# A change to a kernel

A Trainium2 kernel in raw Bass. Each change is traced through the code before it is run; then its result is given, and at the end why.

## The inputs

From the reference program:

~~~python
kernel_name = 'mk_seq_preln_d1_jaxref_r8_2db59b'
_drawn_inputs = setup_inputs
def setup_inputs(seed: int=0):
    np.random.seed(seed)
    _w = jnp.asarray
    def _L0_attn_setup():
        import jax, jax.numpy as jnp
        import numpy as np
        EMBED_DIM = 128
        key = jax.random.key(seed)
        ks = jax.random.split(key, 9)
        B, S, D = (4, 512, EMBED_DIM)
        s = 1.0 / np.sqrt(D)
        inp = {'x': jax.random.normal(ks[0], (B, S, D), dtype=jnp.float32)}
        names = ['q', 'k', 'v', 'out']
        for i, n in enumerate(names):
            inp[f'w_{n}'] = jax.random.uniform(ks[1 + 2 * i], (D, D), jnp.float32, -s, s)
            inp[f'b_{n}'] = jax.random.uniform(ks[2 + 2 * i], (D,), jnp.float32, -s, s)
        return inp
    _L0_attn_in = _L0_attn_setup()
    def _L0_ffn_setup():
        import jax, jax.numpy as jnp
        import numpy as np
        B, S, H, I, E = (2, 512, 128, 64, 8)
        key = jax.random.key(seed)
        ks = jax.random.split(key, 5)
        scale_h = 1.0 / np.sqrt(H)
        scale_i = 1.0 / np.sqrt(I)
        return {'hidden_states': jax.random.normal(ks[0], (B, S, H), dtype=jnp.float32), 'gate_w': jax.random.normal(ks[1], (E, H), dtype=jnp.float32) * scale_h, 'w_gate': jax.random.normal(ks[2], (E, I, H), dtype=jnp.float32) * scale_h, 'w_up': jax.random.normal(ks[3], (E, I, H), dtype=jnp.float32) * scale_h, 'w_down': jax.random.normal(ks[4], (E, H, I), dtype=jnp.float32) * scale_i}
    _L0_ffn_in = _L0_ffn_setup()
    _d = {'L0_attn_x': _L0_attn_in['x'], 'L0_attn_w_q': _L0_attn_in['w_q'], 'L0_attn_b_q': _L0_attn_in['b_q'], 'L0_attn_w_k': _L0_attn_in['w_k'], 'L0_attn_b_k': _L0_attn_in['b_k'], 'L0_attn_w_v': _L0_attn_in['w_v'], 'L0_attn_b_v': _L0_attn_in['b_v'], 'L0_attn_w_out': _L0_attn_in['w_out'], 'L0_attn_b_out': _L0_attn_in['b_out'], 'L0_ffn_gate_w': _L0_ffn_in['gate_w'], 'L0_ffn_w_gate': _L0_ffn_in['w_gate'], 'L0_ffn_w_up': _L0_ffn_in['w_up'], 'L0_ffn_w_down': _L0_ffn_in['w_down']}
    _x0 = _d['L0_attn_x']
    _d['L0_attn_x'] = jax.random.normal(jax.random.fold_in(jax.random.key(seed), 1), (8, 256, 128), dtype=_x0.dtype)
    del _x0
    return _d
def setup_inputs(seed=0):
    import zlib
    import numpy as np
    out = dict(_drawn_inputs(seed))
    spreads = {}
    factors = {'L0_attn_b_q': 4.869, 'L0_attn_b_k': 8.0}
    for name, (base, spread) in spreads.items():
        noise = np.random.default_rng([zlib.crc32(name.encode()), seed]).standard_normal(out[name].shape)
        drawn = base * np.exp(spread * noise) if base else spread * noise
        out[name] = jnp.asarray(drawn.astype(out[name].dtype))
    for name, factor in factors.items():
        out[name] = (out[name] * factor).astype(out[name].dtype)
    return out
~~~

## The kernel

This version passes the check below. Parts that the changes do not touch are left out, as marked.

~~~python
from contextlib import ExitStack
import concourse.bass as bass
from concourse import mybir
F32 = mybir.dt.float32
F32R = mybir.dt.float32r
BF16 = mybir.dt.bfloat16
ALU = mybir.AluOpType
ACT = mybir.ActivationFunctionType
AX_X = mybir.AxisListType.X
P = 128
D = 128
BATCHES, SEQ = 8, 256
EXPERTS, HIDDEN = 8, 64
BT = SEQ // P
TILES = BATCHES * BT
CHUNKS = EXPERTS * HIDDEN // P
PER_CHUNK = P // HIDDEN
SCALE = float(D) ** -0.5
EPS = 1e-5
PENALTY = -1e30
LOOPED = 3
AHEAD = 2 * BT
PAIRS = (BATCHES - LOOPED) // 2
WQ, WK, WV, WOT, BQ, BK, BV = 0, D, 2 * D, 3 * D, 4 * D, 4 * D + 1, 4 * D + 2
ATTN_COLS = 4 * D + 3
def layer_kernel(nc, x, attn_w, bo, gate_up_t, down_t, router_t, out):
    with ExitStack() as ctx:
        def sb(name, shape, dt=F32):
            return ctx.enter_context(nc.sbuf_tensor(name, shape, dt))
        def bank(name):
            return ctx.enter_context(nc.psum_tensor(name, [P, 512], F32))
        def sem(name):
            return ctx.enter_context(nc.semaphore(name))
# ... lines 34 to 37 left out
        attn_sb = sb("attn_sb", [P, ATTN_COLS])
# ... lines 39 to 44 left out
        ident = sb("ident", [P, P])
# ... lines 46 to 53 left out
        m_sb = sb("m_sb", [P, D])
        q_bias = sb("q_bias", [P, 1])
# ... lines 56 to 62 left out
        xn = sb("xn", [P, 2, BT, D])
        xn_t = sb("xn_t", [P, 2, SEQ])
# ... lines 65 to 79 left out
        xm_t = sb("xm_t", [P, 2, SEQ])
# ... lines 81 to 88 left out
        xs = sb("xs", [P, 2, BT, D])
        xs_hi = sb("xs_hi", [P, 2, SEQ], F32R)
        xs_lo = sb("xs_lo", [P, 2, SEQ], F32R)
        unrouted_t = sb("unrouted_t", [EXPERTS, 2, SEQ], BF16)
        hid_t = sb("hid_t", [P, 2, CHUNKS, SEQ])
        tanh_g = sb("tanh_g", [P, 2, SEQ])
        silu2 = sb("silu2", [P, 2, SEQ])
        turn_bank = bank("turn_bank")
        query_bank = bank("query_bank")
        score_bank = bank("score_bank")
        probs_bank = bank("probs_bank")
        attn_bank = bank("attn_bank")
        gate_up_banks = (bank("gate_up_even"), bank("gate_up_odd"))
        down_bank = bank("down_bank")
        wide_banks = (*gate_up_banks, score_bank, probs_bank)
        x_first_in, x_rest_in = sem("x_first_in"), sem("x_rest_in")
        attn_in, bo_in, gate_up_in, down_in, router_in = (
            sem("attn_in"), sem("bo_in"), sem("gate_up_in"), sem("down_in"), sem("router_in"))
        out_stored = sem("out_stored")
        filled, wide_set = sem("filled"), sem("wide_set")
        ident_set, penalty_set, prefer_set = sem("ident_set"), sem("penalty_set"), sem("prefer_set")
        m_multiplied, vo_w_multiplied, bias_multiplied = (
            sem("m_multiplied"), sem("vo_w_multiplied"), sem("bias_multiplied"))
        m_ready, vo_w_ready, bias_ready = sem("m_ready"), sem("vo_w_ready"), sem("bias_ready")
        split_hi, split_ready = sem("split_hi"), sem("split_ready")
        stats1_done, mv1_done, var1_done, rstd1_done, shift1_done = (
            sem("stats1_done"), sem("mv1_done"), sem("var1_done"), sem("rstd1_done"), sem("shift1_done"))
        xn_done, xn_turned, xn_t_ready = sem("xn_done"), sem("xn_turned"), sem("xn_t_ready")
        q_multiplied, q_ready = sem("q_multiplied"), sem("q_ready")
        vo_multiplied, vo_ready = sem("vo_multiplied"), sem("vo_ready")
# ... lines 119 to 122 left out
        attended, x_mid_done = sem("attended"), sem("x_mid_done")
        stats2_done, mv2_done, var2_done, rstd2_done, xm_done = (
            sem("stats2_done"), sem("mv2_done"), sem("var2_done"), sem("rstd2_done"), sem("xm_done"))
        xm_turned, xm_t_ready = sem("xm_turned"), sem("xm_t_ready")
        logits_done, top_done, top_exp_done = sem("logits_done"), sem("top_done"), sem("top_exp_done")
        is_top_done, ranked_done, first_done, unrouted_done = (
            sem("is_top_done"), sem("ranked_done"), sem("first_done"), sem("unrouted_done"))
        exp_top1_done, route_w_done = sem("exp_top1_done"), sem("route_w_done")
        unrouted_turned, unrouted_t_ready = sem("unrouted_turned"), sem("unrouted_t_ready")
        xs_done, xs_turned, xs_hi_ready, xs_lo_ready = (
            sem("xs_done"), sem("xs_turned"), sem("xs_hi_ready"), sem("xs_lo_ready"))
        gate_up_done, tanh_done, silu_done, hid_done = (
            sem("gate_up_done"), sem("tanh_done"), sem("silu_done"), sem("hid_done"))
# ... lines 136 to 138 left out
        def batch_tiles(buffer, b):
            return buffer[:, bass.ds(b * BT, BT), :]
        def tile_of(buffer, b, t):
            return buffer[:, bass.ds(b * BT + t, 1), :].rearrange("p a d -> p (a d)")
        def cols(t, width=P):
            return slice(t * width, (t + 1) * width)
        block = ctx.enter_context(nc.Block())
        @block.sync
        def _(sp):
            sp.dma_start(x_all[:, 0:AHEAD, :], x_dram[:, 0:AHEAD, :]).then_inc(x_first_in, 16)
            sp.dma_start(x_all[:, AHEAD:TILES, :], x_dram[:, AHEAD:TILES, :]).then_inc(x_rest_in, 16)
            sp.dma_start(down_w[:, :, :], down_t.rearrange("(c p) d -> p c d", p=P)).then_inc(down_in, 16)
            with sp.Fori(0, BATCHES) as h:
                sp.wait_ge(y_done, h + 1)
                sp.dma_start(batch_tiles(out_dram, h), batch_tiles(y_all, h)).then_inc(out_stored, 16)
            sp.wait_ge(out_stored, 16 * BATCHES)
        @block.gpsimd
        def _(pool):
            nc.gpsimd.memset(ident[:, :], 0.0).then_inc(ident_set, 1)
            pool.wait_ge(ident_set, 1)
            nc.gpsimd.affine_select(out=ident[:, :], in_=ident[:, :], compare_op=ALU.not_equal, fill=1.0,
                                    base=0, pattern=[[-1, P]], channel_multiplier=1).then_inc(ident_set, 1)
            def inverse_std1(lo, hi, step):
                pool.wait_ge(mv1_done, hi)
                nc.gpsimd.tensor_tensor(rstd1[:, lo:hi], mv1[:, lo:hi, 1], eps[:, lo:hi], ALU.add
                                        ).then_inc(var1_done, 1)
                pool.wait_ge(var1_done, step)
                nc.gpsimd.tensor_tensor(rstd1[:, lo:hi], rstd1[:, lo:hi], half_neg[:, lo:hi], ALU.pow
                                        ).then_inc(rstd1_done, 1)
            def inverse_std2(j, p):
                pool.wait_ge(mv2_done, j + 1)
                nc.gpsimd.tensor_tensor(var2[:, p, :], mv2[:, p, :, 1], eps[:, 0:BT], ALU.add
                                        ).then_inc(var2_done, 1)
                pool.wait_ge(var2_done, j + 1)
                nc.gpsimd.tensor_tensor(rstd2[:, p, :], var2[:, p, :], half_neg[:, 0:BT], ALU.pow
                                        ).then_inc(rstd2_done, 1)
            def add_bias(i):
                bias = out_bias[:, :].rearrange("p (a d) -> p a d", a=1).broadcast_to([P, BT, D])
                nc.gpsimd.tensor_tensor(batch_tiles(x_bias, i), batch_tiles(x_all, i), bias, ALU.add
                                        ).then_inc(x_bias_ready, 1)
# ... lines 179 to 186 left out
            nc.gpsimd.iota(prefer[:, :, :], pattern=[[0, BT], [-1, EXPERTS]], base=EXPERTS,
                           channel_multiplier=0, allow_small_or_imprecise_dtypes=True).then_inc(prefer_set, 1)
            inverse_std1(AHEAD, LOOPED * BT, 2)
            inverse_std1(LOOPED * BT, TILES, 3)
# ... lines 191 to 206 left out
        def _(act):
            act.dma_start(attn_sb[:, :], attn_w).then_inc(attn_in, 16)
            act.dma_start(bo_row[:, :], bo).then_inc(bo_in, 16)
            act.dma_start(gate_up[:, :, :, :], gate_up_t.rearrange("d (a c p) -> d a c p", a=2, p=P)
                          ).then_inc(gate_up_in, 16)
            act.dma_start(router_w[:, :], router_t).then_inc(router_in, 16)
            nc.scalar.preload_act_table(ACT.Exp)
            def keep_vo_product():
                product = gate_up_banks[1]
                act.wait_ge(vo_w_multiplied, 1)
                nc.scalar.activation(vo_sb[:, 0:D], product[:, 0:D], ACT.Copy)
                nc.scalar.activation(vo_sb[:, D:D + 1], product[:, D:D + 1], ACT.Copy, scale=SCALE
                                     ).then_inc(vo_w_ready, 1)
            def keep_biases():
                products = gate_up_banks[0]
                act.wait_ge(bias_multiplied, 1)
                nc.scalar.activation(qk_bias[:, :], products[:, D:D + 1], ACT.Copy, scale=SCALE)
                nc.scalar.activation(out_bias[:, :], products[:, 0:D], ACT.Copy).then_inc(bias_ready, 1)
            def normalise1(i, p):
                for t in range(BT):
                    tile = bass.ds(i * BT + t, 1)
                    last = nc.scalar.activation(xn[:, p, t, :], tile_of(x_all, i, t), ACT.Identity,
                                                scale=rstd1[:, tile], bias=shift1[:, tile])
                last.then_inc(xn_done, 1)
            def keep_xn(i, p, source=turn_bank):
                act.wait_ge(xn_turned, i + 1)
                nc.scalar.activation(xn_t[:, p, :], source[:, 0:SEQ], ACT.Copy).then_inc(xn_t_ready, 1)
            def keep_q(i, p, source=query_bank):
                act.wait_ge(q_multiplied, i + 1)
                nc.scalar.activation(q_t[:, p, :], source[:, 0:SEQ], ACT.Identity, scale=SCALE,
                                     bias=q_bias[:, 0:1]).then_inc(q_ready, 1)
            def keep_vo(i, p, source=probs_bank):
                act.wait_ge(vo_multiplied, i + 1)
                nc.scalar.activation(vo[:, p, :, :],
                                     source[:, 0:BT * (D + 1)].rearrange("p (t n) -> p t n", t=BT),
                                     ACT.Copy).then_inc(vo_ready, 1)
            def exponents(i, p, source=score_bank):
                act.wait_ge(bias_done, i + 1)
                for t in range(BT):
                    last = nc.scalar.activation(probs[:, p, t, :], source[:, cols(t, SEQ)], ACT.Exp,
                                                bias=exp_bias[:, p, t:t + 1], accum_out=row_sum[:, p, t:t + 1])
                last.then_inc(exp_done, 1)
            def keep_probs(i, p, source=probs_bank):
                act.wait_ge(probs_turned, i + 1)
                nc.scalar.activation(probs_t[:, p, :, :], source[:, :].rearrange("p (j i) -> p j i", j=BT),
                                     ACT.Copy).then_inc(probs_t_ready, 1)
            def keep_xm(j, p):
                act.wait_ge(xm_turned, j + 1)
                nc.scalar.activation(xm_t[:, p, :], turn_bank[:, 0:SEQ], ACT.Copy).then_inc(xm_t_ready, 1)
            def exp_of_top(j, p):
                act.wait_ge(top_done, j + 1)
                nc.scalar.activation(exp_top[:, p, :], top[:, p, :], ACT.Exp, scale=-1.0).then_inc(top_exp_done, 1)
            def weigh_xm(j, p):
                act.wait_ge(route_w_done, j + 1)
                for t in range(BT):
                    last = nc.scalar.activation(xs[:, p, t, :], xm[:, p, t, :], ACT.Copy,
                                                scale=route_w[:, p, t:t + 1])
                last.then_inc(xs_done, 1)
            def keep_unrouted(j, p):
                act.wait_ge(unrouted_turned, j + 1)
                nc.scalar.activation(unrouted_t[:, p, :], query_bank[0:EXPERTS, 0:SEQ], ACT.Copy
                                     ).then_inc(unrouted_t_ready, 1)
            def round_xs(j, p):
                act.wait_ge(xs_turned, j + 1)
                nc.scalar.activation(xs_hi[:, p, :], turn_bank[:, 0:SEQ], ACT.Copy).then_inc(xs_hi_ready, 1)
            def tanh_of_gate(h, c, banks=gate_up_banks):
                act.wait_ge(gate_up_done, CHUNKS * h + c + 1)
                if c >= 2:
                    act.wait_ge(silu_done, CHUNKS * h + c - 1)
                nc.scalar.activation(tanh_g[:, c % 2, :], banks[c % len(banks)][:, 0:SEQ], ACT.Tanh, scale=0.5
                                     ).then_inc(tanh_done, 1)
            def round_weights():
                act.wait_ge(gate_up_in, 16)
                nc.scalar.activation(gate_up_hi[:, :, :, :], gate_up[:, :, :, :], ACT.Copy).then_inc(split_hi, 1)
            even_bank, odd_bank = gate_up_banks
            keep_xn(0, 0)
            act.wait_ge(shift1_done, 1)
            act.wait_ge(xn_done, 1)
            normalise1(1, 1)
            keep_vo_product()
            keep_xn(1, 1, attn_bank)
            keep_q(0, 0)
            act.wait_ge(shift1_done, 2)
            normalise1(2, 0)
            keep_vo(0, 0)
            keep_q(1, 1, turn_bank)
            keep_biases()
            keep_vo(1, 1, attn_bank)
            keep_xn(2, 0, even_bank)
            keep_q(2, 0, odd_bank)
            exponents(0, 0)
            keep_probs(0, 0)
            exponents(1, 1, down_bank)
            keep_probs(1, 1, query_bank)
            keep_vo(2, 0, turn_bank)
            act.wait_ge(shift1_done, 3)
            normalise1(3, 1)
            exponents(2, 0, even_bank)
            round_weights()
            keep_probs(2, 0, odd_bank)
            keep_xm(0, 0)
            exp_of_top(0, 0)
            weigh_xm(0, 0)
            keep_unrouted(0, 0)
            round_xs(0, 0)
            def one_pass(i, j, h, a, p):
                keep_xm(j, a)
                tanh_of_gate(h, 0)
                keep_xn(i, a)
                exp_of_top(j, a)
                tanh_of_gate(h, 1)
                keep_q(i, a)
                keep_vo(i, a)
                weigh_xm(j, a)
                tanh_of_gate(h, 2)
                exponents(i, a)
                tanh_of_gate(h, 3)
                keep_unrouted(j, a)
                round_xs(j, a)
                keep_probs(i, a)
            with act.Fori(0, PAIRS) as pair:
                for p in range(2):
# ... lines 329 to 332 left out
            for j, h in ((6, 5), (7, 6)):
                keep_xm(j, j % 2)
                tanh_of_gate(h, 0, wide_banks)
                exp_of_top(j, j % 2)
                tanh_of_gate(h, 1, wide_banks)
# ... lines 338 to 345 left out
        def _(dve):
# ... lines 347 to 349 left out
            def statistics1(lo, hi):
                for t in range(lo, hi):
                    nc.vector.bn_stats(stats1[:, t, :], x_all[:, t, :]).then_inc(stats1_done, 1)
                for t in range(lo, hi):
                    dve.wait_ge(stats1_done, t + 1)
                    nc.vector.bn_aggr(mv1[:, t, :], stats1[:, t, :]).then_inc(mv1_done, 1)
            def mean_shift(lo, hi, step):
                dve.wait_ge(rstd1_done, step)
                nc.vector.scalar_tensor_tensor(out=shift1[:, lo:hi], in0=mv1[:, lo:hi, 0], scalar=-1.0,
                                               in1=rstd1[:, lo:hi], op0=ALU.mult, op1=ALU.mult
                                               ).then_inc(shift1_done, 1)
            def row_shift(i, p):
                dve.wait_ge(vo_ready, i + 1)
                nc.vector.tensor_scalar(shift[:, p, :], vo[:, p, :, D], qk_bias[:, 0:1], None, ALU.add
                                        ).then_inc(shift_done, 1)
            def row_maxima(i, p, source=score_bank):
                dve.wait_ge(scored, i + 1)
                nc.vector.tensor_reduce(neg_max[:, p, :], source[:, :].rearrange("p (t j) -> p t j", t=BT),
                                        AX_X, ALU.max, negate=True).then_inc(max_done, 1)
                dve.wait_ge(shift_done, i + 1)
                dve.wait_ge(max_done, i + 1)
                nc.vector.tensor_tensor(neg_max_less[:, p, :], neg_max[:, p, :], shift[:, p, :], ALU.subtract
                                        ).then_inc(less_done, 1)
                dve.wait_ge(less_done, i + 1)
                nc.vector.tensor_tensor(exp_bias[:, p, :], neg_max_less[:, p, :], shift[:, p, :], ALU.add
                                        ).then_inc(bias_done, 1)
            def row_inverse(i, p):
                dve.wait_ge(exp_done, i + 1)
                nc.vector.reciprocal(row_inv[:, p, :], row_sum[:, p, :]).then_inc(row_inv_done, 1)
            def add_attention(i, p, source=attn_bank):
                dve.wait_ge(x_bias_ready, i + 1)
                dve.wait_ge(row_inv_done, i + 1)
                dve.wait_ge(attended, i + 1)
                for t in range(BT):
                    last = nc.vector.scalar_tensor_tensor(
                        out=tile_of(x_mid, i, t), in0=source[:, cols(t)], scalar=row_inv[:, p, t:t + 1],
                        in1=tile_of(x_bias, i, t), op0=ALU.mult, op1=ALU.add)
                last.then_inc(x_mid_done, 1)
            def carry_wait():
                nc.vector.memset(scratch[:, :], 0.0)
            def statistics2(j, p):
                dve.wait_ge(x_mid_done, j + 1)
                carry_wait()
                for t in range(BT):
                    last = nc.vector.bn_stats(stats2[:, p, t, :], tile_of(x_mid, j, t))
                last.then_inc(stats2_done, 1)
            def moments2(j, p):
                dve.wait_ge(stats2_done, j + 1)
                carry_wait()
                for t in range(BT):
                    last = nc.vector.bn_aggr(mv2[:, p, t, :], stats2[:, p, t, :])
                last.then_inc(mv2_done, 1)
            def normalise1(i, p):
                for t in range(BT):
                    last = nc.vector.tensor_scalar(xn[:, p, t, :], x_all[:, i * BT + t, :],
                                                   mv1[:, i * BT + t, 0:1], rstd1[:, i * BT + t:i * BT + t + 1],
                                                   ALU.subtract, ALU.mult)
                last.then_inc(xn_done, 1)
            def normalise2(j, p):
                dve.wait_ge(rstd2_done, j + 1)
                for t in range(BT):
                    last = nc.vector.tensor_scalar(xm[:, p, t, :], tile_of(x_mid, j, t), mv2[:, p, t, 0:1],
                                                   rstd2[:, p, t:t + 1], ALU.subtract, ALU.mult)
                last.then_inc(xm_done, 1)
            def route(j, p):
                logits = query_bank[:, 0:BT * EXPERTS].rearrange("p (t e) -> p t e", t=BT)
                def spread(v):
                    return v[:, p, :].rearrange("p (t a) -> p t a", a=1).broadcast_to([P, BT, EXPERTS])
                dve.wait_ge(logits_done, j + 1)
                nc.vector.tensor_reduce(top[:, p, :], logits, AX_X, ALU.max).then_inc(top_done, 1)
                dve.wait_ge(top_done, j + 1)
                nc.vector.tensor_tensor(is_top[:, p, :, :], logits, spread(top), ALU.is_equal
                                        ).then_inc(is_top_done, 1)
                dve.wait_ge(is_top_done, j + 1)
                nc.vector.tensor_tensor(ranked[:, p, :, :], is_top[:, p, :, :], prefer[:, :, :], ALU.mult
                                        ).then_inc(ranked_done, 1)
                dve.wait_ge(top_exp_done, j + 1)
                nc.vector.tensor_scalar(exp_top1[:, p, :], exp_top[:, p, :], 1.0, None, ALU.add
                                        ).then_inc(exp_top1_done, 1)
                dve.wait_ge(ranked_done, j + 1)
                nc.vector.tensor_reduce(first[:, p, :], ranked[:, p, :, :], AX_X, ALU.max).then_inc(first_done, 1)
                dve.wait_ge(exp_top1_done, j + 1)
                nc.vector.reciprocal(route_w[:, p, :], exp_top1[:, p, :]).then_inc(route_w_done, 1)
                dve.wait_ge(first_done, j + 1)
                nc.vector.tensor_tensor(unrouted[:, p, :, :], ranked[:, p, :, :], spread(first), ALU.not_equal
                                        ).then_inc(unrouted_done, 1)
            def rest_of_xs(j, p):
                dve.wait_ge(xs_hi_ready, j + 1)
                nc.vector.tensor_tensor(xs_lo[:, p, :], turn_bank[:, 0:SEQ], xs_hi[:, p, :].bitcast(F32),
                                        ALU.subtract).then_inc(xs_lo_ready, 1)
            def hidden(h, p, c, banks=gate_up_banks):
                gate_up_bank = banks[c % len(banks)]
                dve.wait_ge(tanh_done, CHUNKS * h + c + 1)
                nc.vector.scalar_tensor_tensor(out=silu2[:, c % 2, :], in0=tanh_g[:, c % 2, :], scalar=1.0,
                                               in1=gate_up_bank[:, 0:SEQ], op0=ALU.add, op1=ALU.mult
                                               ).then_inc(silu_done, 1)
                dve.wait_ge(silu_done, CHUNKS * h + c + 1)
                nc.vector.scalar_tensor_tensor(out=hid_t[:, p, c, :], in0=gate_up_bank[:, SEQ:2 * SEQ], scalar=0.5,
                                               in1=silu2[:, c % 2, :], op0=ALU.mult, op1=ALU.mult
                                               ).then_inc(hid_done, 1)
            def add_experts(h):
                dve.wait_ge(down_done, h + 1)
                nc.vector.tensor_tensor(batch_tiles(y_all, h),
                                        down_bank[:, 0:BT * D].rearrange("p (t d) -> p t d", t=BT),
                                        batch_tiles(x_mid, h), ALU.add).then_inc(y_done, 1)
            def keep_m():
                dve.wait_ge(m_multiplied, 1)
                nc.vector.tensor_copy(m_sb[:, :], gate_up_banks[0][:, 0:D]).then_inc(m_ready, 1)
                nc.vector.tensor_scalar(q_bias[:, :], gate_up_banks[0][:, D:D + 1], SCALE, None, ALU.mult
                                        ).then_inc(m_ready, 1)
            dve.wait_ge(x_first_in, 16)
            statistics1(0, AHEAD)
            dve.wait_ge(attn_in, 16)
            nc.vector.tensor_copy(bv_wide[:, :], attn_sb[:, BV:BV + 1].broadcast_to([P, P])).then_inc(wide_set, 1)
            nc.vector.tensor_copy(bq_wide[:, :], attn_sb[:, BQ:BQ + 1].broadcast_to([P, P])).then_inc(wide_set, 1)
            keep_m()
            dve.wait_ge(rstd1_done, 1)
# ... lines 467 to 474 left out
            row_shift(0, 0)
            row_maxima(0, 0)
            row_shift(1, 1)
            row_maxima(1, 1, down_bank)
            mean_shift(LOOPED * BT, TILES, 3)
            row_inverse(0, 0)
            add_attention(0, 0)
            statistics2(0, 0)
            moments2(0, 0)
            row_inverse(1, 1)
            row_shift(2, 0)
            row_maxima(2, 0, gate_up_banks[0])
            normalise2(0, 0)
            add_attention(1, 1, score_bank)
            statistics2(1, 1)
            moments2(1, 1)
            dve.wait_ge(prefer_set, 1)
            route(0, 0)
            row_inverse(2, 0)
            normalise2(1, 1)
            add_attention(2, 0, down_bank)
            rest_of_xs(0, 0)
            statistics2(2, 0)
            moments2(2, 0)
            def one_pass(i, j, h, a, p):
                route(j, a)
                hidden(h, p, 0)
                hidden(h, p, 1)
                row_shift(i, a)
                row_maxima(i, a)
                hidden(h, p, 2)
                hidden(h, p, 3)
                row_inverse(i, a)
                rest_of_xs(j, a)
            with dve.Fori(0, PAIRS) as pair:
                for p in range(2):
                    i, j, h = pair * 2 + (LOOPED + p), pair * 2 + (LOOPED + p - 2), pair * 2 + (LOOPED + p - 3)
# ... lines 512 to 523 left out
            for j, h in ((6, 5), (7, 6)):
                route(j, j % 2)
                if h == 5:
                    normalise2(7, 1)
                for c in range(CHUNKS):
                    hidden(h, h % 2, c, wide_banks)
                rest_of_xs(j, j % 2)
                add_experts(h)
            for c in range(CHUNKS):
                hidden(7, 1, c, wide_banks)
            add_experts(7)
        @block.tensor
        def _(pe):
            wq, wk, wv, wo_t = (attn_sb[:, w:w + D] for w in (WQ, WK, WV, WOT))
            def m_product():
                pe.wait_ge(attn_in, 16)
                nc.tensor.matmul(gate_up_banks[0][:, 0:D], wq, wk, start=True, stop=True)
                nc.tensor.matmul(gate_up_banks[0][:, D:D + 1], wk, attn_sb[:, BQ:BQ + 1], start=True, stop=True
                                 ).then_inc(m_multiplied, 1)
            def vo_product():
                nc.tensor.matmul(gate_up_banks[1][:, 0:D], wv, wo_t, start=True, stop=True)
                nc.tensor.matmul(gate_up_banks[1][:, D:D + 1], wq, attn_sb[:, BK:BK + 1], start=True, stop=True
                                 ).then_inc(vo_w_multiplied, 1)
            def bias_products():
                biases = gate_up_banks[0]
                pe.wait_ge(m_ready, 2)
                pe.wait_ge(wide_set, 2)
                nc.tensor.matmul(biases[:, D:D + 1], bq_wide[:, :], attn_sb[:, BK:BK + 1], start=True, stop=True)
                pe.wait_ge(filled, 3)
                pe.wait_ge(bo_in, 16)
                nc.tensor.matmul(biases[:, 0:D], bv_wide[:, :], wo_t, start=True, stop=False)
                nc.tensor.matmul(biases[:, 0:D], ones[0:1, :], bo_row[:, :], start=False, stop=True
                                 ).then_inc(bias_multiplied, 1)
            def turn(source, p, done, target=turn_bank):
                for t in range(BT):
                    last = nc.tensor.transpose(target[:, cols(t)], source[:, p, t, :], ident[:, :])
                last.then_inc(done, 1)
            def turn_xn(i, p, target=turn_bank):
                pe.wait_ge(xn_done, i + 1)
                turn(xn, p, xn_turned, target)
            def query(i, p, target=query_bank):
                pe.wait_ge(xn_t_ready, i + 1)
                nc.tensor.matmul(target[:, 0:SEQ], m_sb[:, :], xn_t[:, p, :], start=True, stop=True
                                 ).then_inc(q_multiplied, 1)
            def value(i, p, target=probs_bank):
                pe.wait_ge(xn_t_ready, i + 1)
                for t in range(BT):
                    last = nc.tensor.matmul(target[:, cols(t, D + 1)], xn_t[:, p, cols(t)], vo_sb[:, :],
                                            start=True, stop=True)
                last.then_inc(vo_multiplied, 1)
            def scores(i, p, target=score_bank):
                pe.wait_ge(q_ready, i + 1)
                for t in range(BT):
                    last = nc.tensor.matmul(target[:, cols(t, SEQ)], q_t[:, p, cols(t)], xn_t[:, p, :],
                                            start=True, stop=True)
                last.then_inc(scored, 1)
            def turn_probs(i, p, target=probs_bank):
                pe.wait_ge(vo_ready, i + 1)
                pe.wait_ge(exp_done, i + 1)
                for j in range(BT):
                    for t in range(BT):
                        last = nc.tensor.transpose(target[:, j * SEQ + t * P:j * SEQ + (t + 1) * P],
                                                   probs[:, p, t, cols(j)], ident[:, :])
                last.then_inc(probs_turned, 1)
            def attend(i, p, target=attn_bank):
                pe.wait_ge(probs_t_ready, i + 1)
                for t in range(BT):
                    for j in range(BT):
                        last = nc.tensor.matmul(target[:, cols(t)], probs_t[:, p, j, cols(t)],
                                                vo[:, p, j, 0:D], start=(j == 0), stop=(j == BT - 1))
                last.then_inc(attended, 1)
            def turn_xm(j, p):
                pe.wait_ge(xm_done, j + 1)
                turn(xm, p, xm_turned)
            def logits(j, p):
                pe.wait_ge(xm_t_ready, j + 1)
                for t in range(BT):
                    last = nc.tensor.matmul(query_bank[:, cols(t, EXPERTS)], xm_t[:, p, cols(t)],
                                            router_w[:, :], start=True, stop=True)
                last.then_inc(logits_done, 1)
            def turn_unrouted(j, p):
                pe.wait_ge(unrouted_done, j + 1)
                for t in range(BT):
                    last = nc.tensor.transpose(query_bank[0:EXPERTS, cols(t)], unrouted[:, p, t, :], ident[:, :])
                last.then_inc(unrouted_turned, 1)
            def turn_xs(j, p):
                pe.wait_ge(xs_done, j + 1)
                turn(xs, p, xs_turned)
            def gate_and_up(h, p, c, banks=gate_up_banks):
                target = banks[c % len(banks)]
                if c == 0:
                    pe.wait_ge(xs_lo_ready, h + 1)
                    pe.wait_ge(unrouted_t_ready, h + 1)
                if c >= len(banks):
                    pe.wait_ge(hid_done, CHUNKS * h + c + 1 - len(banks))
                for which in range(2):
                    half = target[:, cols(which, SEQ)]
                    w_hi, w_lo = gate_up_hi[:, which, c, :], gate_up_lo[:, which, c, :]
                    if which == 0:
                        nc.tensor.matmul(half, penalty[:, c, :, :].rearrange("e s i -> e (s i)"),
                                         unrouted_t[:, p, :], start=True, stop=False)
                    nc.tensor.matmul(half, w_lo, xs_hi[:, p, :], start=(which == 1), stop=False)
                    nc.tensor.matmul(half, w_hi, xs_lo[:, p, :], start=False, stop=False)
                    last = nc.tensor.matmul(half, w_hi, xs_hi[:, p, :], start=False, stop=True)
                last.then_inc(gate_up_done, 1)
            def down(h, p, t, chunks):
                pe.wait_ge(hid_done, CHUNKS * h + chunks[-1] + 1)
                for c in chunks:
                    last = nc.tensor.matmul(down_bank[:, cols(t)], hid_t[:, p, c, cols(t)], down_w[:, c, :],
                                            start=(c == 0), stop=(c == CHUNKS - 1))
                if t == BT - 1 and c == CHUNKS - 1:
                    last.then_inc(down_done, 1)
            every = list(range(CHUNKS))
            even_bank, odd_bank = gate_up_banks
            m_product()
            vo_product()
            pe.wait_ge(ident_set, 2)
            turn_xn(0, 0)
            bias_products()
            query(0, 0)
            pe.wait_ge(vo_w_ready, 1)
            turn_xn(1, 1, attn_bank)
            value(0, 0)
            query(1, 1, turn_bank)
            scores(0, 0)
            value(1, 1, attn_bank)
            scores(1, 1, down_bank)
            pe.wait_ge(bias_ready, 1)
# ... lines 652 to 658 left out
            attend(1, 1, score_bank)
            turn_probs(2, 0, odd_bank)
            turn_xm(0, 0)
            pe.wait_ge(router_in, 16)
            logits(0, 0)
            attend(2, 0, down_bank)
            turn_unrouted(0, 0)
            turn_xs(0, 0)
            pe.wait_ge(split_ready, 1)
            pe.wait_ge(penalty_set, 2)
            pe.wait_ge(down_in, 16)
            def one_pass(i, j, h, a, p):
                pe.wait_ge(xs_lo_ready, h + 1)
                turn_xm(j, a)
                gate_and_up(h, p, 0)
                pe.wait_ge(xm_t_ready, j + 1)
                turn_xn(i, a)
                logits(j, a)
                gate_and_up(h, p, 1)
                pe.wait_ge(is_top_done, j + 1)
                query(i, a)
                value(i, a)
                scores(i, a)
                gate_and_up(h, p, 2)
                gate_and_up(h, p, 3)
                turn_unrouted(j, a)
                turn_xs(j, a)
                down(h, p, 0, [0, 1, 2])
                turn_probs(i, a)
                down(h, p, 0, [3])
                down(h, p, 1, every)
                attend(i, a)
            with pe.Fori(0, PAIRS) as pair:
                for p in range(2):
                    one_pass(pair * 2 + (LOOPED + p), pair * 2 + (LOOPED + p - 2), pair * 2 + (LOOPED + p - 3),
                             1 - p, p)
            one_pass(7, 5, 4, 1, 0)
            for j, h in ((6, 5), (7, 6)):
                pe.wait_ge(xs_lo_ready, h + 1)
                gate_and_up(h, h % 2, 0, wide_banks)
                turn_xm(j, j % 2)
                gate_and_up(h, h % 2, 1, wide_banks)
                logits(j, j % 2)
                gate_and_up(h, h % 2, 2, wide_banks)
                gate_and_up(h, h % 2, 3, wide_banks)
                turn_unrouted(j, j % 2)
                turn_xs(j, j % 2)
# ... lines 706 to 713 left out
def kernel(**inputs):
# ... lines 715 to 717 left out
    def f32(name):
        return np.asarray(inputs[name])
    def column(name):
        return f32(name).reshape(D, 1)
# ... lines 722 to 733 left out
    for name, a in arrays.items():
        a = np.ascontiguousarray(a)
        sent[f"in_{name}"] = a
        args.append(nc.dram_tensor(f"in_{name}", a.shape, mybir.dt.from_np(a.dtype), kind="ExternalInput").ap())
    out = nc.dram_tensor("out_x", [BATCHES, SEQ, D], F32, kind="ExternalOutput").ap()
# ... lines 739 to 742 left out
~~~

## The check

Each version is built for the chip and then run in the instruction-level simulator with its race detector on. The run must end, and the outputs must be finite and agree with the reference within bounds. A version can fail by a data race, a semaphore race, a deadlock, NaN or inf, wrong values, a read of memory that it has not written, or a refusal by the build. The simulator fills memory that was never written with NaN and refuses most reads of bytes that still belong to an earlier tile.

## Change 1, to the kernel above

~~~diff
--- before.py
+++ after.py
@@ -98,9 +98,10 @@
         score_bank = bank("score_bank")
         probs_bank = bank("probs_bank")
         attn_bank = bank("attn_bank")
-        gate_up_banks = (bank("gate_up_even"), bank("gate_up_odd"))
+        even_bank, odd_bank = bank("gate_up_even"), bank("gate_up_odd")
         down_bank = bank("down_bank")
-        wide_banks = (*gate_up_banks, score_bank, probs_bank)
+        loop_banks = (even_bank, odd_bank, attn_bank, even_bank)
+        wide_banks = (even_bank, odd_bank, score_bank, probs_bank)
         x_first_in, x_rest_in = sem("x_first_in"), sem("x_rest_in")
         attn_in, bo_in, gate_up_in, down_in, router_in = (
             sem("attn_in"), sem("bo_in"), sem("gate_up_in"), sem("down_in"), sem("router_in"))
@@ -212,13 +213,13 @@
             act.dma_start(router_w[:, :], router_t).then_inc(router_in, 16)
             nc.scalar.preload_act_table(ACT.Exp)
             def keep_vo_product():
-                product = gate_up_banks[1]
+                product = odd_bank
                 act.wait_ge(vo_w_multiplied, 1)
                 nc.scalar.activation(vo_sb[:, 0:D], product[:, 0:D], ACT.Copy)
                 nc.scalar.activation(vo_sb[:, D:D + 1], product[:, D:D + 1], ACT.Copy, scale=SCALE
                                      ).then_inc(vo_w_ready, 1)
             def keep_biases():
-                products = gate_up_banks[0]
+                products = even_bank
                 act.wait_ge(bias_multiplied, 1)
                 nc.scalar.activation(qk_bias[:, :], products[:, D:D + 1], ACT.Copy, scale=SCALE)
                 nc.scalar.activation(out_bias[:, :], products[:, 0:D], ACT.Copy).then_inc(bias_ready, 1)
@@ -269,16 +270,15 @@
             def round_xs(j, p):
                 act.wait_ge(xs_turned, j + 1)
                 nc.scalar.activation(xs_hi[:, p, :], turn_bank[:, 0:SEQ], ACT.Copy).then_inc(xs_hi_ready, 1)
-            def tanh_of_gate(h, c, banks=gate_up_banks):
+            def tanh_of_gate(h, c, banks=loop_banks):
                 act.wait_ge(gate_up_done, CHUNKS * h + c + 1)
                 if c >= 2:
                     act.wait_ge(silu_done, CHUNKS * h + c - 1)
-                nc.scalar.activation(tanh_g[:, c % 2, :], banks[c % len(banks)][:, 0:SEQ], ACT.Tanh, scale=0.5
+                nc.scalar.activation(tanh_g[:, c % 2, :], banks[c][:, 0:SEQ], ACT.Tanh, scale=0.5
                                      ).then_inc(tanh_done, 1)
             def round_weights():
                 act.wait_ge(gate_up_in, 16)
                 nc.scalar.activation(gate_up_hi[:, :, :, :], gate_up[:, :, :, :], ACT.Copy).then_inc(split_hi, 1)
-            even_bank, odd_bank = gate_up_banks
             keep_xn(0, 0)
             act.wait_ge(shift1_done, 1)
             act.wait_ge(xn_done, 1)
@@ -292,9 +292,10 @@
             keep_q(1, 1, turn_bank)
             keep_biases()
             keep_vo(1, 1, attn_bank)
+            round_weights()
             keep_xn(2, 0, even_bank)
+            exponents(0, 0)
             keep_q(2, 0, odd_bank)
-            exponents(0, 0)
             keep_probs(0, 0)
             exponents(1, 1, down_bank)
             keep_probs(1, 1, query_bank)
@@ -302,7 +303,6 @@
             act.wait_ge(shift1_done, 3)
             normalise1(3, 1)
             exponents(2, 0, even_bank)
-            round_weights()
             keep_probs(2, 0, odd_bank)
             keep_xm(0, 0)
             exp_of_top(0, 0)
@@ -311,15 +311,15 @@
             round_xs(0, 0)
             def one_pass(i, j, h, a, p):
                 keep_xm(j, a)
+                keep_xn(i, a, query_bank)
                 tanh_of_gate(h, 0)
-                keep_xn(i, a)
                 exp_of_top(j, a)
-                tanh_of_gate(h, 1)
                 keep_q(i, a)
                 keep_vo(i, a)
                 weigh_xm(j, a)
+                tanh_of_gate(h, 1)
+                exponents(i, a)
                 tanh_of_gate(h, 2)
-                exponents(i, a)
                 tanh_of_gate(h, 3)
                 keep_unrouted(j, a)
                 round_xs(j, a)
@@ -411,8 +411,8 @@
                     last = nc.vector.tensor_scalar(xm[:, p, t, :], tile_of(x_mid, j, t), mv2[:, p, t, 0:1],
                                                    rstd2[:, p, t:t + 1], ALU.subtract, ALU.mult)
                 last.then_inc(xm_done, 1)
-            def route(j, p):
-                logits = query_bank[:, 0:BT * EXPERTS].rearrange("p (t e) -> p t e", t=BT)
+            def route(j, p, source=query_bank):
+                logits = source[:, 0:BT * EXPERTS].rearrange("p (t e) -> p t e", t=BT)
                 def spread(v):
                     return v[:, p, :].rearrange("p (t a) -> p t a", a=1).broadcast_to([P, BT, EXPERTS])
                 dve.wait_ge(logits_done, j + 1)
@@ -437,8 +437,8 @@
                 dve.wait_ge(xs_hi_ready, j + 1)
                 nc.vector.tensor_tensor(xs_lo[:, p, :], turn_bank[:, 0:SEQ], xs_hi[:, p, :].bitcast(F32),
                                         ALU.subtract).then_inc(xs_lo_ready, 1)
-            def hidden(h, p, c, banks=gate_up_banks):
-                gate_up_bank = banks[c % len(banks)]
+            def hidden(h, p, c, banks=loop_banks):
+                gate_up_bank = banks[c]
                 dve.wait_ge(tanh_done, CHUNKS * h + c + 1)
                 nc.vector.scalar_tensor_tensor(out=silu2[:, c % 2, :], in0=tanh_g[:, c % 2, :], scalar=1.0,
                                                in1=gate_up_bank[:, 0:SEQ], op0=ALU.add, op1=ALU.mult
@@ -454,8 +454,8 @@
                                         batch_tiles(x_mid, h), ALU.add).then_inc(y_done, 1)
             def keep_m():
                 dve.wait_ge(m_multiplied, 1)
-                nc.vector.tensor_copy(m_sb[:, :], gate_up_banks[0][:, 0:D]).then_inc(m_ready, 1)
-                nc.vector.tensor_scalar(q_bias[:, :], gate_up_banks[0][:, D:D + 1], SCALE, None, ALU.mult
+                nc.vector.tensor_copy(m_sb[:, :], even_bank[:, 0:D]).then_inc(m_ready, 1)
+                nc.vector.tensor_scalar(q_bias[:, :], even_bank[:, D:D + 1], SCALE, None, ALU.mult
                                         ).then_inc(m_ready, 1)
             dve.wait_ge(x_first_in, 16)
             statistics1(0, AHEAD)
@@ -483,7 +483,7 @@
             moments2(0, 0)
             row_inverse(1, 1)
             row_shift(2, 0)
-            row_maxima(2, 0, gate_up_banks[0])
+            row_maxima(2, 0, even_bank)
             normalise2(0, 0)
             add_attention(1, 1, score_bank)
             statistics2(1, 1)
@@ -497,11 +497,11 @@
             statistics2(2, 0)
             moments2(2, 0)
             def one_pass(i, j, h, a, p):
-                route(j, a)
+                route(j, a, score_bank)
                 hidden(h, p, 0)
-                hidden(h, p, 1)
                 row_shift(i, a)
                 row_maxima(i, a)
+                hidden(h, p, 1)
                 hidden(h, p, 2)
                 hidden(h, p, 3)
                 row_inverse(i, a)
@@ -537,15 +537,15 @@
             wq, wk, wv, wo_t = (attn_sb[:, w:w + D] for w in (WQ, WK, WV, WOT))
             def m_product():
                 pe.wait_ge(attn_in, 16)
-                nc.tensor.matmul(gate_up_banks[0][:, 0:D], wq, wk, start=True, stop=True)
-                nc.tensor.matmul(gate_up_banks[0][:, D:D + 1], wk, attn_sb[:, BQ:BQ + 1], start=True, stop=True
+                nc.tensor.matmul(even_bank[:, 0:D], wq, wk, start=True, stop=True)
+                nc.tensor.matmul(even_bank[:, D:D + 1], wk, attn_sb[:, BQ:BQ + 1], start=True, stop=True
                                  ).then_inc(m_multiplied, 1)
             def vo_product():
-                nc.tensor.matmul(gate_up_banks[1][:, 0:D], wv, wo_t, start=True, stop=True)
-                nc.tensor.matmul(gate_up_banks[1][:, D:D + 1], wq, attn_sb[:, BK:BK + 1], start=True, stop=True
+                nc.tensor.matmul(odd_bank[:, 0:D], wv, wo_t, start=True, stop=True)
+                nc.tensor.matmul(odd_bank[:, D:D + 1], wq, attn_sb[:, BK:BK + 1], start=True, stop=True
                                  ).then_inc(vo_w_multiplied, 1)
             def bias_products():
-                biases = gate_up_banks[0]
+                biases = even_bank
                 pe.wait_ge(m_ready, 2)
                 pe.wait_ge(wide_set, 2)
                 nc.tensor.matmul(biases[:, D:D + 1], bq_wide[:, :], attn_sb[:, BK:BK + 1], start=True, stop=True)
@@ -595,10 +595,10 @@
             def turn_xm(j, p):
                 pe.wait_ge(xm_done, j + 1)
                 turn(xm, p, xm_turned)
-            def logits(j, p):
+            def logits(j, p, target=query_bank):
                 pe.wait_ge(xm_t_ready, j + 1)
                 for t in range(BT):
-                    last = nc.tensor.matmul(query_bank[:, cols(t, EXPERTS)], xm_t[:, p, cols(t)],
+                    last = nc.tensor.matmul(target[:, cols(t, EXPERTS)], xm_t[:, p, cols(t)],
                                             router_w[:, :], start=True, stop=True)
                 last.then_inc(logits_done, 1)
             def turn_unrouted(j, p):
@@ -609,13 +609,13 @@
             def turn_xs(j, p):
                 pe.wait_ge(xs_done, j + 1)
                 turn(xs, p, xs_turned)
-            def gate_and_up(h, p, c, banks=gate_up_banks):
-                target = banks[c % len(banks)]
+            def gate_and_up(h, p, c, banks=loop_banks):
+                target = banks[c]
                 if c == 0:
                     pe.wait_ge(xs_lo_ready, h + 1)
                     pe.wait_ge(unrouted_t_ready, h + 1)
-                if c >= len(banks):
-                    pe.wait_ge(hid_done, CHUNKS * h + c + 1 - len(banks))
+                if banks[c] in banks[:c]:
+                    pe.wait_ge(hid_done, CHUNKS * h + banks.index(banks[c]) + 1)
                 for which in range(2):
                     half = target[:, cols(which, SEQ)]
                     w_hi, w_lo = gate_up_hi[:, which, c, :], gate_up_lo[:, which, c, :]
@@ -634,7 +634,6 @@
                 if t == BT - 1 and c == CHUNKS - 1:
                     last.then_inc(down_done, 1)
             every = list(range(CHUNKS))
-            even_bank, odd_bank = gate_up_banks
             m_product()
             vo_product()
             pe.wait_ge(ident_set, 2)
@@ -670,24 +669,25 @@
             def one_pass(i, j, h, a, p):
                 pe.wait_ge(xs_lo_ready, h + 1)
                 turn_xm(j, a)
+                pe.wait_ge(unrouted_t_ready, h + 1)
+                turn_xn(i, a, query_bank)
                 gate_and_up(h, p, 0)
-                pe.wait_ge(xm_t_ready, j + 1)
-                turn_xn(i, a)
-                logits(j, a)
-                gate_and_up(h, p, 1)
-                pe.wait_ge(is_top_done, j + 1)
+                logits(j, a, score_bank)
                 query(i, a)
                 value(i, a)
+                pe.wait_ge(is_top_done, j + 1)
                 scores(i, a)
+                gate_and_up(h, p, 1)
+                pe.wait_ge(x_mid_done, i)
                 gate_and_up(h, p, 2)
                 gate_and_up(h, p, 3)
                 turn_unrouted(j, a)
                 turn_xs(j, a)
+                turn_probs(i, a)
                 down(h, p, 0, [0, 1, 2])
-                turn_probs(i, a)
+                attend(i, a)
                 down(h, p, 0, [3])
                 down(h, p, 1, every)
-                attend(i, a)
             with pe.Fori(0, PAIRS) as pair:
                 for p in range(2):
                     one_pass(pair * 2 + (LOOPED + p), pair * 2 + (LOOPED + p - 2), pair * 2 + (LOOPED + p - 3),
~~~

### Trace

1. The diff, in order.
- Bank names: `loop_banks` is (even, odd, attn, even); `wide_banks` is as before in content.
- ACT: `keep_vo_product` and `keep_biases` renamed; `tanh_of_gate` indexes `banks[c]`.
- ACT prologue: `round_weights()` moves ahead of `keep_xn(2, 0, even_bank)`; `exponents(0, 0)` moves ahead of `keep_q(2, 0, odd_bank)`.
- ACT `one_pass`: `keep_xn` reads query_bank; tanh 1 and tanh 2 move later.
- DVE: `route` takes a source (score_bank in the loop); `hidden` indexes `banks[c]`; hidden 1 follows `row_maxima`.
- PE: `logits` takes a target; `gate_and_up` waits only on a repeated bank; `one_pass` is reordered, with new waits on unrouted_t_ready and x_mid_done.

2. Names and space. Still eight banks, created in the same order. `even_bank` and `odd_bank` now sit in the enclosing function, so dropping the two local unpackings leaves the nested uses resolvable. No operand changes engine or memory kind.

3. ACT prologue. Can `exponents(0, 0)` before `keep_q(2, 0)` form a cycle? It needs bias_done 1, from `row_maxima(0, 0)`, which needs scored 1 and vo_ready 1. `scores(0, 0)` is printed before PE's `bias_ready` wait, and `keep_vo(0, 0)` is earlier on ACT. DVE lines 467 to 474 are left out. The passing order showed only that DVE did not need exp_done 1 for `keep_q(2)`; DVE reaches `row_maxima(0, 0)` through statistics and shifts, and none of its printed waits names q_ready. Does any reader infer q_ready 3 from exp_done 1? `scores` has its own `pe.wait_ge(q_ready, i + 1)`. Closed on the printed lines.

4. `round_weights` early: it waits for `gate_up_in` 16, met by a DMA issued at the head of the ACT queue, and writes gate_up_hi, whose consumers follow split_hi. No cycle.

5. query_bank in `one_pass`, first trip i=3, j=1, h=0. PE waits `unrouted_t_ready` 1, so `keep_unrouted(0)` has finished reading query_bank; then `turn_xn(3, a, query_bank)` writes it. ACT `keep_xn` reads it and raises xn_t_ready to 4; `query` waits for 4 before overwriting. `keep_q` reads, and `scores` waits q_ready 4. Only after that does `turn_unrouted(1)` write. The middle trip i=5, h=2 uses 3, 6, 6, and the last, i=7, h=4, uses 5, 8, 8. Every handover has its own wait.

6. turn_bank: `turn_xm(j)` follows `xs_lo_ready, h + 1`, whose producer is the last reader, `rest_of_xs(h)`. `turn_xs(j)` comes after `logits`, which waited `xm_t_ready, j + 1`, so `keep_xm` has read. The removed separate xm_t_ready wait only guarded the former `turn_xn` into turn_bank.

7. score_bank: may `logits(j)` land on live data? In steady state the last reader is `exponents(i-1)`, and `turn_probs(i-1)` waited exp_done i on PE. On the first trip the last reader is `add_attention(1, 1, score_bank)`. `logits(1)` needs xm_t_ready 2, which follows xm_done 2 from `normalise2(1, 1)`, issued on DVE after that `add_attention`; the Trainium skill's PSUM page calls the VectorE queue strict FIFO. Then `scores(3)` waits `is_top_done` 2, and `is_top` is the second and last reader of the logits. The wait moved from before `query` to before `scores`, matching the bank that now holds them.

8. probs_bank: `value(i)` writes it after `attend(i-1)` waited `probs_t_ready, i`. `turn_probs(i)` waits vo_ready i+1. Safe.

9. even_bank, used by chunks 0 and 3. Chunk 0 waits xs_lo_ready h+1, raised after `hidden(h-1, 3)` on DVE; on the first trip `turn_probs(2, 0)` had already waited exp_done 3, covering `exponents(2, 0, even_bank)`. For c=3, `banks[c] in banks[:c]` is true and index is 0, so the wait is hid_done 4h+1: 1, 9 and 17 for h=0, 2, 4. That is raised by the second read of chunk 0, after tanh 0. For c=1 and c=2 the test is false by identity of distinct handles. In the wide set no bank repeats, matching the old `c >= 4` that never held.

10. odd_bank: chunk 1 only. Its last reader, `hidden(h-1, 1)`, precedes `rest_of_xs(h)`. On the first trip `keep_probs(2, 0, odd_bank)` is covered by `attend(2, 0)` waiting probs_t_ready 3.

11. attn_bank, the new sharing. Chunk 2 overwrites what `add_attention(i-1)` reads. `pe.wait_ge(x_mid_done, i)` needs i increments, so the one from i-1 is included: 3 at the first trip, met by the prologue's `add_attention(2, 0)`; 5 in the middle; 7 last. The loop's call is in left-out lines 512 to 523; three calls precede the loop, so the increment for i-1 belongs to an earlier trip and cannot wait on this chunk.
Afterwards `attend(i)` overwrites chunk 2. `down(h, p, 0, [0, 1, 2])` is now before it and waits hid_done 4h+3, the second DVE read of chunk 2. That ordering holds.

12. down_bank: `attend` sits between the two parts of t=0, but targets attn_bank, so its start flag clears bits only in another bank; the skill's zero region is one bank. t=1 starts after chunk 3 of t=0. The earlier reader `add_experts(h-1)` lies in left-out lines; hid_done 4h+3 covers it if it belongs to the earlier trip.

13. Scratch buffers. tanh 2 waits silu_done 4h+1 and tanh 3 waits 4h+2, so tanh_g slots are free. tanh 0 and 1 of the next h follow chunks issued after xs_lo_ready, hence after both old silu reads.

14. Queue cycle. PE: xm, xn, chunk 0, logits, query, value, is_top, scores, chunk 1, 2, 3. ACT: xm, xn, tanh 0, top exponent, q, vo, weigh, tanh 1, exponents, tanh 2, 3. DVE: route, hidden 0, shift, maxima, hidden 1, 2, 3. Route needs the top exponent, which follows tanh 0, which needs only chunk 0. Scores needs is_top and q, both ready without chunk 1. Exponents needs maxima, which precedes hidden 1. Chunk 3 needs hidden 0. PE's exp_done wait now comes before down and is fed by ACT before tanh 2. Every edge points backwards, so no cycle appears.

15. The tail. `logits(6)` uses query_bank again; chunk 0 of h=5 waits unrouted_t_ready 6, so `keep_unrouted(5)` has read, and `route` defaults to the same bank. The wide score and probs banks follow exp_done 8 and probs_t_ready 8 from the last `one_pass`. even_bank's chunk 3 of h=4 is read before xs_lo_ready 6.

16. Weighing. No fault stands. The riskiest access is chunk 2 and `attend` sharing attn_bank; `pe.wait_ge(x_mid_done, i)` closes one side and hid_done 4h+3 in `down` the other. Residual doubt lies in the left-out loop tails. The forecast is a pass.

Verdict before the run: it passes the check (chance of passing: 90 in 100).

### Result

The version passed the check.

## Why change 1 passed

A near version failed with a data race:

~~~text
PsumBankConflict: PSUM bank conflict (core 0): Activation READ(turn_bank) and the earlier PE WRITE(turn_bank) both use PSUM bank 0, partitions 0-31, and nothing orders them: the earlier instruction is PE instruction #64 and engine Activation is only synchronized with PE instructions through #62.
Prior Instruction I-1161 :  PE Matmult out=[dt.float32@turn_bank_set+384:[[512, 128], [1, 128]]] in=[dt.float32@ident_set:[[128, 128], [1, 128]], dt.float32@xn_set+384:[[512, 128], [1, 128]]] start_tensor_calc=True stop_tensor_calc=True is_transpose=True tile_size=(128, 128) tile_position=(0, 0)  update:S[xn_turned]++1
[cut]
~~~

From that version to this one:

~~~diff
--- before.py
+++ after.py
@@ -232,5 +232,5 @@
             def keep_xn(i, p, source=turn_bank):
                 act.wait_ge(xn_turned, i + 1)
-                nc.scalar.activation(xn_t[:, p, :], source[:, SEQ:2 * SEQ], ACT.Copy).then_inc(xn_t_ready, 1)
+                nc.scalar.activation(xn_t[:, p, :], source[:, 0:SEQ], ACT.Copy).then_inc(xn_t_ready, 1)
             def keep_q(i, p, source=query_bank):
                 act.wait_ge(q_multiplied, i + 1)
@@ -312,5 +312,5 @@
             def one_pass(i, j, h, a, p):
                 keep_xm(j, a)
-                keep_xn(i, a)
+                keep_xn(i, a, query_bank)
                 tanh_of_gate(h, 0)
                 exp_of_top(j, a)
@@ -555,11 +555,11 @@
                 nc.tensor.matmul(biases[:, 0:D], ones[0:1, :], bo_row[:, :], start=False, stop=True
                                  ).then_inc(bias_multiplied, 1)
-            def turn(source, p, done, target=turn_bank, at=0):
-                for t in range(BT):
-                    last = nc.tensor.transpose(target[:, cols(at + t)], source[:, p, t, :], ident[:, :])
+            def turn(source, p, done, target=turn_bank):
+                for t in range(BT):
+                    last = nc.tensor.transpose(target[:, cols(t)], source[:, p, t, :], ident[:, :])
                 last.then_inc(done, 1)
             def turn_xn(i, p, target=turn_bank):
                 pe.wait_ge(xn_done, i + 1)
-                turn(xn, p, xn_turned, target, BT)
+                turn(xn, p, xn_turned, target)
             def query(i, p, target=query_bank):
                 pe.wait_ge(xn_t_ready, i + 1)
@@ -670,5 +670,6 @@
                 pe.wait_ge(xs_lo_ready, h + 1)
                 turn_xm(j, a)
-                turn_xn(i, a)
+                pe.wait_ge(unrouted_t_ready, h + 1)
+                turn_xn(i, a, query_bank)
                 gate_and_up(h, p, 0)
                 logits(j, a, score_bank)
~~~

The place that the near version breaks is the start of `one_pass`. PE turns `xm` into `turn_bank`, then turns `xn` while ACT may still be in `keep_xm`, reading `turn_bank[:, 0:SEQ]`. The change removes `pe.wait_ge(xm_t_ready, j + 1)` from before `turn_xn`; in the kernel before it, that wait kept the second write behind the read.

The line that makes the removal sound is `turn_xn(i, a, query_bank)`. It is paired with `keep_xn(i, a, query_bank)` and guarded by `pe.wait_ge(unrouted_t_ready, h + 1)`, which waits for the last ACT read of that bank.

The near version kept `turn_xn(i, a)` in `turn_bank`, shifted to the upper half by `BT`, without the wait. The message names the PE write at `turn_bank_set+384`, instruction #64, with ACT synchronized only through #62. The ACT reader is `keep_xm`: `keep_xn` waits on `xn_turned`, which #64 itself increments, this trip's `round_xs` comes after `keep_xn` on ACT, and the trip before's is behind PE's `xs_lo_ready` wait.

Disjoint columns do not help. The message reports a conflict by bank and partitions, and the Trainium skill's PSUM page gives the same rule: two engines on one bank and quadrant collide even at different addresses. The later `turn_xs` into `turn_bank` follows `logits`, whose own `xm_t_ready` wait covers the read.

The trace in hindsight. The forecast was right. Steps 5 and 6 decided it: the `unrouted_t_ready` wait protects `query_bank`, and the dropped `xm_t_ready` wait "only guarded the former `turn_xn` into turn_bank". The near version, with that transpose still in `turn_bank`, shows the second point. The opening of step 11 does not hold on the first trip: `add_attention(2, 0, down_bank)` reads `down_bank`, and there the wait covers the older read of `attn_bank` by `add_attention(0, 0)`, which is earlier on DVE.

Step 16 ranked `attn_bank` as riskiest; no failing run shown tests that.

Steps 3, 4, 11, 12 and 15 lean on left-out lines. Step 11's "belongs to an earlier trip" depends on where the loop calls `add_attention`. The pass settles in the simulator that no race or deadlock arises there; a chip run is not run.

To carry over. When a change drops a wait before a PSUM write, check whether the write moved to another bank whose last reader is awaited. Moving it to other columns of the same bank does not separate it from another engine's read.
